# A change to a kernel

A Trainium2 kernel in raw Bass. Each change is traced through the code before it is run; then its result is given, and at the end why.

## The inputs

From the reference program:

~~~python
kernel_name = 'mk_recurrent_d1_jaxref_r4_d57f1f'
~~~

The reference program's inputs, by name, type and shape:

~~~text
L0_attn_hidden_states: float32 [1, 2048, 512]
L0_attn_W_qkv: float32 [512, 4096]
L0_attn_W_z: float32 [512, 2048]
L0_attn_W_b: float32 [512, 16]
L0_attn_W_a: float32 [512, 16]
L0_attn_conv_w: float32 [4096, 4]
L0_attn_dt_bias: float32 [16]
L0_attn_A_log: float32 [16]
L0_attn_norm_weight: float32 [128]
L0_attn_W_out: float32 [2048, 512]
L0_ffn_gate_w: float32 [8, 512]
L0_ffn_w1: float32 [8, 512, 2048]
L0_ffn_b1: float32 [8, 2048]
L0_ffn_w2: float32 [8, 2048, 512]
L0_ffn_b2: float32 [8, 512]
~~~

## The kernel

This version passes the check below. Parts that the changes do not touch are left out, as marked.

~~~python
from contextlib import ExitStack
import concourse.bass as bass
import numpy as np
from concourse import mybir
P = 128
T, D = 2048, 512
KEY_HEADS, HEADS, HD = 8, 16, 128
KW = 4
EXPERTS, DFF, TOP = 8, 2048, 2
LN_EPS, L2_EPS, RMS_EPS = 1e-5, 1e-6, 1e-6
NT = T // P
ND = D // P
SB = 512
NSB = T // SB
CPS = SB // P
# ... lines 16 to 29 left out
NU = KEY_HEADS * NSB
# ... lines 31 to 33 left out
TPX = NT // XPARTS
GATES = ((0, CPS), (CPS, NT))
FP = 8
FW = DFF // FP
NF = FW // P
FPARTS = [(k, f) for k in range(TOP) for f in range(FP)]
BLOCKS = [(n, sb) for n in range(len(FPARTS)) for sb in range(NSB)]
# ... lines 41 to 66 left out
ffn_bias ffn_bias1 ffn_raw0 ffn_raw1 wo_raw og_in0 og_in1 og_in2 x_res0 x_res1 out0 out1
# ... lines 68 to 75 left out
up_hi gelu ffn_hi gate_tanh wo_hi ogT_hi
h_lo acc0 acc gate wo_scaled ogT_lo gated
ffn_lo wo_lo out_sum
up down turned s_sum
""".split()
def build(nc, x, small_w, group_w, conv_w, dt_bias, a_log, norm_w, w_out, w1, b1, w2, b2, const, where, og_dram, out):
    f32, f32r, u32 = mybir.dt.float32, mybir.dt.float32r, mybir.dt.uint32
    ALU, ACT, AX = mybir.AluOpType, mybir.ActivationFunctionType, mybir.AxisListType
    MUL, ADD, SUB = ALU.mult, ALU.add, ALU.subtract
    top = ExitStack()
    with top:
        S_ = {n: top.enter_context(nc.semaphore(n)) for n in SEMAPHORES}
        def alloc(ctx, name, free, dtype=f32, side="left"):
            return ctx.enter_context(nc.sbuf_tensor(name, [P, *free], dtype, side=side))
        bank = [top.enter_context(nc.psum_tensor(f"bank{i}", [P, 512], f32)) for i in range(8)]
        eg_dram = nc.dram_tensor("eg_dram", (NT, HEADS, P), f32, kind="Internal").ap()
        dec_dram = nc.dram_tensor("dec_dram", (NT, HEADS, P), f32, kind="Internal").ap()
# ... lines 93 to 100 left out
        rw = alloc(top, "rw", [TOP, NT])
# ... lines 102 to 119 left out
        neg_beta = alloc(att, "neg_beta", [NT, HEADS])
        decay = alloc(att, "decay", [NT, HEADS])
        remain = alloc(att, "remain", [NT, HEADS])
        total = alloc(att, "total", [NT, HEADS])
# ... lines 124 to 137 left out
        x_in = alloc(p1, "x_in", [NT, D])
        stats = alloc(p1, "stats", [NT, 6])
        moments = alloc(p1, "moments", [NT, 2])
        rstd = alloc(p1, "rstd", [NT])
# ... lines 142 to 146 left out
        y, w, s, acc = (alloc(p1, f"tmp{i}", [NT, HEADS]) for i in range(4))
        beta = alloc(p1, "beta", [NT, HEADS])
        g = alloc(p1, "g", [NT, HEADS])
        eg = alloc(p1, "eg", [NT, HEADS])
        rows = alloc(p1, "rows", [4, P])
        ab = alloc(p1, "ab", [NT, NAB])
# ... lines 153 to 159 left out
        picked = alloc(p1, "picked", [NT, EXPERTS])
        lmax = alloc(p1, "lmax", [NT])
        lsum = alloc(p1, "lsum", [NT])
# ... lines 163 to 176 left out
        S = alloc(p2b, "S", [REP, HD])
# ... lines 178 to 195 left out
        gate_acc = alloc(top, "gate_acc", [NT, D])
        early = ExitStack()
        bias2 = alloc(early, "bias2", [TOP, D])
        early.close()
        wo_hi = [alloc(top, f"wo_hi{m}", [HEADS // WO, D], f32r) for m in range(WO // 2)]
# ... lines 201 to 265 left out
        def tensor(pe):
# ... lines 267 to 309 left out
            def project(b, kind):
                gr, sb = b // NSB, b % NSB
# ... lines 312 to 343 left out
            def project_z(st, c):
                b = st - 1
                gr, sb = b // NSB, b % NSB
# ... lines 347 to 441 left out
            def chain_keys(b, i):
# ... lines 443 to 445 left out
                if b % NSB == 0 and i == 0:
                    pe.wait_ge(S_["S_zero"], b // NSB + 1)
# ... lines 448 to 581 left out
            def down(j):
                n, sb = BLOCKS[j]
                hb = j % 2
                for c in range(CPS):
# ... lines 586 to 590 left out
                    if i >= 4:
                        pe.wait_ge(S_["acc"], i - 3)
# ... lines 593 to 595 left out
                    r.then_inc(S_["down"], 1)
# ... lines 597 to 608 left out
            def finish(t):
# ... lines 610 to 613 left out
                else:
                    pe.wait_ge(S_["acc"], (NBLK - 1) * CPS + tb + 1)
# ... lines 616 to 648 left out
            for t in range(12, NT):
# ... lines 650 to 662 left out
            for j in range(NBLK):
# ... lines 664 to 669 left out
                down(j)
            for t in range(NT):
                if t + 1 < NT:
                    turn_og(t + 1)
                finish(t)
        def scalar(act):
# ... lines 676 to 718 left out
            def routes():
                for k in range(TOP):
                    act.wait_ge(S_["router"], 1)
                    act.activation(rw[:, k, :], rw[:, k, :], ACT.Exp).then_inc(S_["exp_steps"], 1)
            def split_weights(n):
                gr, (kind, part) = n // len(PARTS), PARTS[n % len(PARTS)]
                act.wait_ge(S_[f"w_raw{n % 2}"], 16 * (n // 2 + 1))
                if gr and kind == "z":
                    act.wait_ge(S_["z_proj"], gr * NSB * CPS)
                elif gr:
                    act.wait_ge(S_[f"proj_{kind}"], gr * NSB)
                act.copy(w_hi[kind][:, :, part * P:(part + 1) * P], w_raw[:, n % 2, :, :]).then_inc(S_["w_hi"], 1)
            def tap(b, kind):
                gr, sb = b // NSB, b % NSB
# ... lines 733 to 848 left out
            def attention_step(st):
                ahead, now, turned, chain = is_block(st + 1), is_block(st), is_block(st - 1), is_block(st - 2)
                group = st // NSB
# ... lines 852 to 863 left out
                if now and st and st % NSB == 0:
# ... lines 865 to 905 left out
                if now and st % NSB == 2 and group + 1 < KEY_HEADS:
# ... lines 907 to 916 left out
                if now and st and st % NSB == 0:
# ... lines 918 to 925 left out
            def split_ffn(n, m):
                i = 2 * n + m - 1
                act.wait_ge(S_[f"ffn_raw{i % 2}"], 16 * (i // 2 + 1))
                if n >= 2:
                    if m == 1:
                        act.wait_ge(S_["up"], (n - 1) * NSB * NF)
                    else:
                        act.wait_ge(S_["down"], (n - 1) * NSB * CPS)
                act.copy(fw[m, "hi", n % 2][:, :], raw[:, i % 2, :]).then_inc(S_["ffn_hi"], 1)
            def up_gelu(i):
                j, ft = i // NF, i % NF
                k, f = FPARTS[BLOCKS[j][0]]
# ... lines 938 to 943 left out
            def up_high(i):
                j, ft = i // NF, i % NF
                if j >= 2 and ft == 0:
                    act.wait_ge(S_["down"], (j - 1) * CPS)
                act.wait_ge(S_["gelu"], i + 1)
                act.copy(h_hi[:, j % 2, ft, :], hid[:, i % 2, :]).then_inc(S_["up_hi"], 1)
            def up(j):
                for i in range(j * NF, (j + 1) * NF):
                    up_gelu(i)
                    up_high(i)
            def gate_tanh(t):
                act.wait_ge(S_["acc"], (len(FPARTS) - 1) * NT + t + 1)
                if t:
                    act.wait_ge(S_["gate"], t)
                act.activation(th3[:, :], gate_acc[:, t, :], ACT.Tanh, scale=0.5).then_inc(S_["gate_tanh"], 1)
            def split_out(m):
                act.wait_ge(S_["wo_scaled"], m + 1)
                if m == 2:
                    act.wait_ge(S_["down"], (len(FPARTS) - 1) * NSB * CPS)
                elif m == 3:
                    act.wait_ge(S_["up"], NBLK * NF)
                act.copy(wo_hi[m][:, :, :], wo_raw[:, :, :]).then_inc(S_["wo_hi"], 1)
            def turned_og(t):
                tb = t % 2
                for m in range(4):
                    act.wait_ge(S_["turned"], 4 * t + m + 1)
                    if t >= 2 and m == 0:
                        act.wait_ge(S_["s_sum"], t - 1)
                    act.copy(ogT_hi[:, tb, 4 * m:4 * m + 4, :], bank[m][:, :].rearrange("p (h t) -> p h t", h=4)).then_inc(S_["ogT_hi"], 1)
            act.wait_ge(S_["small_weights"], 16)
            act.copy(sw_hi[:, :, :], sw[:, :, :]).then_inc(S_["sw_hi"], 1)
            for t in range(CPS):
                turned_x(t)
            for n in range(2):
                split_weights(n)
            turned_x(4)
            small(0)
            turned_x(5)
            small_in(0)
            exponents(0)
            turned_x(6)
            tap(0, "k")
            turned_x(7)
            tap(0, "q")
            rates(0)
            turned_x(8)
            turned_x(9)
            silu(0, "k")
            silu(0, "q")
            squares_q(0)
            for n in range(2, 4):
                split_weights(n)
            small(1)
            turned_x(10)
            small_in(1)
            turned_x(11)
            tap(1, "k")
            tap(1, "q")
            for n in range(4, len(PARTS)):
                split_weights(n)
            for t in range(12, 14):
                turned_x(t)
            silu(1, "k")
            silu(1, "q")
            for t in range(14, NT):
                turned_x(t)
            small(2)
            small_in(2)
            tap(0, "v0")
            small(3)
            small_in(3)
            exponents(1)
            rates(1)
            routes()
            for st in range(1, NU + 2):
                attention_step(st)
            up_high(0)
            up_gelu(1)
            up_high(1)
            for j in range(NBLK):
                n, sb = BLOCKS[j]
                if sb == 0 and n + 1 < len(FPARTS):
                    split_ffn(n + 1, 1)
                if sb == 1 and n + 1 < len(FPARTS):
# ... lines 1028 to 1034 stand in the diff
                if n == len(FPARTS) - 1 and sb == 0:
                    split_out(2)
                if n == len(FPARTS) - 1 and sb == 2:
# ... lines 1038 to 1048 stand in the diff
                for t in range(q * TPX, (q + 1) * TPX):
                    dve.bn_stats(stats[:, t, :], x_in[:, t, :]).then_inc(S_["stats"], 1)
                    dve.wait_ge(S_["stats"], 2 * t + 1)
                    dve.bn_aggr(moments[:, t, :], stats[:, t, :]).then_inc(S_["stats"], 1)
                dve.wait_ge(S_["stats"], 2 * (q + 1) * TPX)
                r = slice(q * TPX, (q + 1) * TPX)
                dve.tensor_scalar(rstd[:, r], moments[:, r, 1], LN_EPS, None, ADD).then_inc(S_["var"], 1)
            def normalise(t):
                dve.wait_ge(S_["rstd"], t // TPX + 1)
                dve.tensor_scalar(x_in[:, t, :], x_in[:, t, :], moments[:, t, 0:1], rstd[:, t:t + 1], SUB, MUL).then_inc(S_["xn"], 1)
            def low_part(t):
                dst = slice(t * P, (t + 1) * P)
                dve.wait_ge(S_["xn_hi"], t + 1)
                dve.tensor_tensor(xn_lo[:, :, dst], turn_bank(t)[:, :].rearrange("p (k c) -> p k c", k=ND), xn_hi[:, :, dst].bitcast(f32), SUB).then_inc(S_["xn_lo"], 1)
            steps = 0
            def gate_step(i):
                nonlocal steps
                steps += 1
                i.then_inc(S_["softplus_steps"], 1)
                dve.wait_ge(S_["softplus_steps"], steps)
            def gate_start(p):
                r = slice(*GATES[p])
                dve.wait_ge(S_["ab_in"], (1, NSB)[p])
                dve.tensor_tensor(y[:, r, :], a_[:, r, :], bc_heads(dtb, r.stop - r.start), ADD).then_inc(S_["beta"], 1)
                dve.wait_ge(S_["beta"], 4 * p + 1)
                gate_step(dve.tensor_scalar(g[:, r, :], y[:, r, :], 0.0, None, ALU.max))
            def score_parts():
                dve.reduce_sum(score_part[:, :], lg.rearrange("p t e -> p e t"), AX.X).then_inc(S_["score_parts"], 1)
            def gate_series(p):
                r = slice(*GATES[p])
                dve.wait_ge(S_["exp_steps"], EXP_Y[p])
                gate_step(dve.tensor_scalar(s[:, r, :], w[:, r, :], 2.0, None, ADD))
                gate_step(dve.reciprocal(s[:, r, :], s[:, r, :]))
                gate_step(dve.tensor_tensor(s[:, r, :], w[:, r, :], s[:, r, :], MUL))
                gate_step(dve.tensor_tensor(w[:, r, :], s[:, r, :], s[:, r, :], MUL))
                gate_step(dve.tensor_scalar(acc[:, r, :], w[:, r, :], 1.0 / (2 * SERIES + 1), None, MUL))
                for k in range(SERIES, 1, -1):
                    gate_step(dve.scalar_tensor_tensor(acc[:, r, :], acc[:, r, :], 1.0 / (2 * k - 1), w[:, r, :], ADD, MUL))
                gate_step(dve.scalar_tensor_tensor(acc[:, r, :], acc[:, r, :], 1.0, s[:, r, :], ADD, MUL))
                gate_step(dve.scalar_tensor_tensor(acc[:, r, :], acc[:, r, :], 2.0, g[:, r, :], MUL, ADD))
                dve.scalar_tensor_tensor(g[:, r, :], acc[:, r, :], -1.0, bc_heads(arate, r.stop - r.start), MUL, MUL).then_inc(S_["softplus"], 1)
                dve.wait_ge(S_["exp_steps"], EXP_B[p])
                dve.tensor_scalar(beta[:, r, :], beta[:, r, :], 1.0, None, ADD).then_inc(S_["beta"], 1)
                dve.wait_ge(S_["beta"], 4 * p + 2)
                dve.reciprocal(beta[:, r, :], beta[:, r, :]).then_inc(S_["beta"], 1)
                dve.wait_ge(S_["beta"], 4 * p + 3)
                dve.tensor_scalar(neg_beta[:, r, :], beta[:, r, :], -1.0, None, MUL).then_inc(S_["beta"], 1)
            def router():
                so, n = S_["router_steps"], 0
                def step(i):
                    nonlocal n
                    n += 1
                    i.then_inc(so, 1)
                    dve.wait_ge(so, n)
                dve.wait_ge(S_["constants1"], 16)
                dve.wait_ge(S_["scores_sum"], 1)
                step(dve.tensor_copy(scores[:, :], bank[7][:, 448:448 + EXPERTS]))
                step(dve.max(best[:, :], scores[:, :]))
                step(dve.max_index(expert[:, :], best[:, :], scores[:, :]))
                step(dve.tensor_copy(expert_f[:, :], expert[:, :]))
                for k in range(TOP):
                    step(dve.tensor_scalar(pick[:, k, :], C["iota"], expert_f[:, k:k + 1], None, ALU.is_equal))
                    step(dve.tensor_tensor(picked[:, :, :], lg, pick[:, k:k + 1, :].to_broadcast([P, NT, EXPERTS]), MUL))
                    step(dve.reduce_sum(rw[:, k, :], picked[:, :, :], AX.X))
                step(dve.tensor_tensor(lmax[:, :], rw[:, 0, :], rw[:, 1, :], ALU.max))
                step(dve.tensor_tensor(rw[:, 0, :], rw[:, 0, :], lmax[:, :], SUB))
                dve.tensor_tensor(rw[:, 1, :], rw[:, 1, :], lmax[:, :], SUB).then_inc(S_["router"], 1)
                dve.wait_ge(S_["exp_steps"], EXP_LOGIT)
                step(dve.tensor_tensor(lsum[:, :], rw[:, 0, :], rw[:, 1, :], ADD))
                step(dve.reciprocal(lsum[:, :], lsum[:, :]))
                step(dve.tensor_tensor(rw[:, 0, :], rw[:, 0, :], lsum[:, :], MUL))
                dve.tensor_tensor(rw[:, 1, :], rw[:, 1, :], lsum[:, :], MUL).then_inc(S_["router"], 1)
            def convolve(b, kind):
                gr = b // NSB
                n = ORDER.index(kind)
                cv = cvx[kind]
                dve.wait_ge(S_[f"tap_{kind}"], b + 1)
                for j in range(1, KW):
                    if j > 1:
                        dve.wait_ge(S_[f"conv_{kind}"], CONV * b + j - 1)
                    at = slice(KW - 1 - j, KW - 1 - j + SB)
                    dve.scalar_tensor_tensor(cv[:, at], P_BANK[kind][:, :], taps[:, 4 * gr + n, j:j + 1], cv[:, at], MUL, ADD).then_inc(S_[f"conv_{kind}"], 1)
            def scan(b, c):
                dve.wait_ge(S_[f"eg{c // 2}"], 16 * (b + 1))
                dve.tensor_tensor_scan(E[:, c, :], E[:, c, :], C["ident2"], 0.0, MUL, ADD).then_inc(S_["E"], 1)
            def key_norms(st, half):
                b, bb = st, st % 4
                gr, sb = b // NSB, b % NSB
# ... lines 1137 to 1145 left out
                for i in range(2):
                    c = 2 * half + i
                    dve.scalar_tensor_tensor(Cn(b, REP * c), KQ_BANK[half][:, i * 2 * P:i * 2 * P + P], 1.0, C["ident"], MUL, MUL,
# ... lines 1149 to 1151 left out
                dve.tensor_scalar(norms[:, bb, r2], norms[:, bb, r2], L2_EPS, None, ADD).then_inc(S_["nk_eps"], 1)
# ... lines 1153 to 1155 left out
                dve.tensor_tensor(c_neg[:, bb, r2, :], neg_beta[:, cg, h0:h0 + REP],
                                  inv_n[:, r2].rearrange("p (c o) -> p c o", o=1).to_broadcast([P, 2, REP]), MUL).then_inc(S_["c_neg"], 1)
                dve.wait_ge(S_["c_neg"], n)
                dve.tensor_tensor(c_rem[:, bb, r2, :], c_neg[:, bb, r2, :], remain[:, cg, h0:h0 + REP], MUL).then_inc(S_["c_rem"], 1)
            def pairs(st, c):
# ... lines 1161 to 1166 left out
                for h in range(REP):
                    r = dve.scalar_tensor_tensor(CnPT(b, REP * c + h), ps, c_neg[:, bb, c, h:h + 1], twice(E[:, c, h * P:(h + 1) * P], 2), MUL, MUL)
                r.then_inc(S_["CP"], 1)
            def query_norms(st):
                bb = st % 4
                dve.wait_ge(S_["q_sq"], st + 1)
                dve.tensor_scalar(q_sq[:, bb, :], q_sq[:, bb, :], L2_EPS, RMS_EPS * HD, ADD, MUL).then_inc(S_["q_eps"], 1)
# ... lines 1174 to 1184 left out
            def chain_R(b, i):
                n = CPS * b + i
                cg, h0 = b % NSB * CPS + i, REP * (b // NSB)
# ... lines 1188 to 1192 left out
                for h in range(REP):
                    r = dve.scalar_tensor_tensor(R[:, h, :], bank[K_BANK][:, h * HD:(h + 1) * HD], decay[:, cg, h0 + h:h0 + h + 1],
                                                 v_tok[:, b % 2, i, h * HD:(h + 1) * HD], MUL, SUB)
# ... lines 1196 to 1201 left out
            def chain_S(b, i):
                n = CPS * b + i
                cg, h0 = b % NSB * CPS + i, REP * (b // NSB)
                dve.wait_ge(S_["state_add"], n + 1)
                for h in range(REP):
                    r = dve.scalar_tensor_tensor(S[:, h, :], S[:, h, :], total[:, cg, h0 + h:h0 + h + 1], bank[K_BANK][:, h * HD:(h + 1) * HD], MUL, ADD)
                r.then_inc(S_["S"], 1)
                if i == CPS - 1 and (b + 1) % NSB == 0 and b + 1 < NU:
                    zero_state(b + 1)
            def variance(p):
                b, half = p // 2, p % 2
                m3 = ms[:, half, :].rearrange("p (c h) -> p c h", c=2)
                dst = norms[:, (b + 2) % 4, CPS:2 * CPS].rearrange("p (c h) -> p c h", c=2) if half == 0 else m3
                qe = q_sq[:, b % 4, 2 * half:2 * half + 2].rearrange("p (c o) -> p c o", o=1).to_broadcast([P, 2, REP])
                dve.wait_ge(S_["squares"], 2 * p + 2)
                dve.wait_ge(S_["q_eps"], b + 1)
                dve.scalar_tensor_tensor(dst, m3, 1.0 / HD, qe, MUL, ADD).then_inc(S_["ms"], 1)
            def gated(p):
                b, half = p // 2, p % 2
                scale = roots[:, (b + 2) % 4, CPS:2 * CPS] if half == 0 else ms[:, half, :]
                dve.wait_ge(S_["factor"], p + 1)
                dve.wait_ge(S_["z_gate"], CPS * b + 2 * half + 2)
                if p >= 2:
                    dve.wait_ge(S_[f"og_out{p % 2}"], 16 * (p // 2))
                for i in range(2):
                    for h in range(REP):
                        at = (REP * i + h) * HD
                        r = dve.scalar_tensor_tensor(og[:, p % 2, i, h, :], bank[O_BANK[p % 2]][:, at:at + HD], scale[:, REP * i + h:REP * i + h + 1],
                                                     z_gate[:, b % 2, 2 * half + i, h * HD:(h + 1) * HD], MUL, MUL)
                r.then_inc(S_["og"], 1)
            def attention_step(st):
                ahead, now, turned, chain, gone = is_block(st + 1), is_block(st), is_block(st - 1), is_block(st - 2), is_block(st - 3)
                if now:
                    key_norms(st, 0)
                if chain:
                    chain_R(st - 2, 0)
                if gone:
                    variance(2 * (st - 3) + 1)
                if now:
                    pairs(st, 0)
                    pairs(st, 1)
                if gone:
                    gated(2 * (st - 3) + 1)
                if now:
                    key_norms(st, 1)
                if chain:
                    chain_S(st - 2, 0)
                if now:
                    pairs(st, 2)
                    pairs(st, 3)
                if chain:
                    chain_R(st - 2, 1)
                if turned:
                    convolve(st - 1, "v1")
                if chain:
                    chain_S(st - 2, 1)
                if now:
                    query_norms(st)
                if ahead:
                    convolve(st + 1, "k")
                if chain:
                    chain_R(st - 2, 2)
                    variance(2 * (st - 2))
                if ahead:
                    scan(st + 1, 0)
                    scan(st + 1, 1)
                if chain:
                    chain_S(st - 2, 2)
                if ahead:
                    convolve(st + 1, "q")
                if turned:
                    diagonal(st - 1)
                if chain:
                    chain_R(st - 2, 3)
                    gated(2 * (st - 2))
                if ahead:
                    scan(st + 1, 2)
                    scan(st + 1, 3)
                if now and st % NSB == 2 and st // NSB + 1 < KEY_HEADS:
                    for n in range(2):
                        split_weights((st // NSB + 1) * len(PARTS) + n)
                if chain:
# ... lines 1284 to 1291 stand in the diff
                hb = j % 2
                for ft in range(NF):
                    i = j * NF + ft
                    dve.wait_ge(S_["up_hi"], i + 1)
                    dve.tensor_tensor(h_lo[:, hb, ft, :], hid[:, i % 2, :], h_hi[:, hb, ft, :].bitcast(f32), SUB).then_inc(S_["h_lo"], 1)
            def down(j):
                n, sb = BLOCKS[j]
# ... lines 1299 to 1311 stand in the diff
            def scale_out(m):
                dve.wait_ge(S_["ffn_bias"], 48)
                dve.wait_ge(S_["wo_raw"], 16 * (m + 1))
                dve.tensor_scalar(wo_raw[:, :, :], wo_raw[:, :, :], nw[:, 0:1], None, MUL).then_inc(S_["wo_scaled"], 1)
            def turned_og(t):
                tb = t % 2
                for m in range(4):
                    hs = slice(4 * m, 4 * m + 4)
                    dve.wait_ge(S_["ogT_hi"], 4 * t + m + 1)
                    dve.tensor_tensor(ogT_lo[:, tb, hs, :], bank[m][:, :].rearrange("p (h t) -> p h t", h=4), ogT_hi[:, tb, hs, :].bitcast(f32), SUB).then_inc(S_["ogT_lo"], 1)
            def finish(t):
                tb = t % 2
                dve.wait_ge(S_["s_sum"], t + 1)
                if t >= 2:
                    dve.wait_ge(S_[f"out{tb}"], 16 * (t // 2))
                else:
                    dve.wait_ge(S_["ffn_lo"], 2 * len(FPARTS))
                dve.scalar_tensor_tensor(y_out[:, tb, :], bank[4 + tb][:, :], 0.5, gate_acc[:, t, :], MUL, MUL).then_inc(S_["gated"], 1)
            def normalise_part(q):
                for t in range(q * TPX, (q + 1) * TPX):
                    normalise(t)
            def low_parts(q):
                for t in range(q * TPX, (q + 1) * TPX):
                    low_part(t)
            stats_of(0)
            stats_of(1)
            normalise_part(0)
            stats_of(2)
            normalise_part(1)
            low_parts(0)
            normalise_part(2)
            low_parts(1)
            for n in range(2):
                split_weights(n)
            stats_of(3)
            normalise_part(3)
            low_parts(2)
            dve.wait_ge(S_["gate_in"], 48)
            gate_start(0)
            stats_of(4)
            gate_series(0)
            normalise_part(4)
            low_parts(3)
            convolve(0, "k")
            convolve(0, "q")
            stats_of(5)
            normalise_part(5)
            low_parts(4)
            stats_of(6)
            normalise_part(6)
            low_parts(5)
            dve.wait_ge(S_["exp_sum"], 3)
            dve.wait_ge(S_["beta"], 4)
            key_norms(0, 0)
            scan(0, 0)
            scan(0, 1)
            pairs(0, 0)
            pairs(0, 1)
            key_norms(0, 1)
            scan(0, 2)
            scan(0, 3)
            pairs(0, 2)
            pairs(0, 3)
            query_norms(0)
            convolve(1, "k")
            stats_of(7)
            normalise_part(7)
            low_parts(6)
            convolve(1, "q")
            low_parts(7)
            convolve(0, "v0")
            gate_start(1)
            score_parts()
            gate_series(1)
            router()
            for c in range(CPS):
                scan(1, c)
            dve.wait_ge(S_["exp_sum"], 6)
            dve.wait_ge(S_["router"], 2)
            dve.wait_ge(S_["beta"], 8)
            zero_state(0)
            for st in range(1, NU + 3):
                attention_step(st)
            up(0)
            for j in range(NBLK):
# ... lines 1397 to 1403 stand in the diff
                if n == 14 and sb == 2:
                    scale_out(2)
                if n == len(FPARTS) - 1 and sb == 2:
# ... lines 1407 to 1421 stand in the diff
                r = slice(q * TPX, (q + 1) * TPX)
                pool.wait_ge(S_["var"], q + 1)
                pool.tensor_tensor(rstd[:, r], rstd[:, r], neg_half_pow[:, 0:TPX], ALU.pow).then_inc(S_["rstd"], 1)
            def clear_inverse():
                pool.wait_ge(S_["xT"], 9)
                pool.memset(VT[:, :, :, :], 0.0)
                pool.memset(V64[:, :, :], 0.0)
            def lengths(b):
                pool.wait_ge(S_["nk_eps"], 2 * b + 2)
                pool.tensor_tensor(roots[:, b % 4, 0:CPS], norms[:, b % 4, 0:CPS], half_pow, ALU.pow).then_inc(S_["k_len"], 1)
            def lengths_and_factor(b):
                if is_block(b):
                    pool.wait_ge(S_["nk_eps"], 2 * b + 2)
                if b >= 4:
                    pool.wait_ge(S_["v_tok"], 2 * (b - 4) + 2)
                pool.wait_ge(S_["ms"], 2 * (b - 2) + 1)
                at = slice(0 if is_block(b) else CPS, 2 * CPS)
                pool.tensor_tensor(roots[:, b % 4, at], norms[:, b % 4, at], powers[:, at], ALU.pow).then_inc(S_["factor"], 1)
            def decayed_query(n):
                b, i = n // CPS, n % CPS
                pool.wait_ge(S_[f"dec{n % 2}"], 16 * (n // 2 + 1))
                pool.wait_ge(S_["act_q"], b + 1)
                if n >= 2:
                    pool.wait_ge(S_["queries"], n - 1)
                pool.tensor_tensor(qd[:, n % 2, :, :], twice(kqT[:, b % KQ_LIFE, i, 1, :]), decb[:, n % 2, :].rearrange("p (h t) -> p h t", h=REP), MUL).then_inc(S_["qd"], 1)
            def factor(p):
                pool.wait_ge(S_["ms"], p + 1)
                pool.tensor_tensor(ms[:, p % 2, :], ms[:, p % 2, :], neg_half_pow, ALU.pow).then_inc(S_["factor"], 1)
            def eliminate(b, first, last):
                vb = b % 2
                if first == 0:
                    pool.wait_ge(S_["a_in"], 16 * (b + 1))
                    pool.wait_ge(S_[f"begin{vb}"], 16 * (b // 2 + 1))
                for j in range(first, last):
                    n, m = B32 - 1 - j, j // SPLIT + 1
                    at = slice(j * B32 + j + 1, (j + 1) * B32)
                    step = SOLVES * b + j
                    if step:
                        pool.wait_ge(S_["solve_step"], step)
                    column = A_in[:, at].rearrange("p (o i) -> p o i", o=1).to_broadcast([P, m, n])
                    pool.tensor_tensor(prod[:, 0:m, 0:n], column, V[:, vb, 0:m, j:j + 1].to_broadcast([P, m, n]), MUL).then_inc(S_["product"], 1)
                    pool.wait_ge(S_["product"], step + 1)
                    pool.tensor_tensor(V[:, vb, 0:m, j + 1:B32], V[:, vb, 0:m, j + 1:B32], prod[:, 0:m, 0:n], ADD).then_inc(S_["solve_step"], 1)
            def split_weights(n):
                gr, (kind, part) = n // len(PARTS), PARTS[n % len(PARTS)]
                cols = slice(part * P, (part + 1) * P)
                pool.wait_ge(S_["w_hi"], n + 1)
                pool.tensor_tensor(w_lo[kind][:, :, cols], w_raw[:, n % 2, :, :], w_hi[kind][:, :, cols].bitcast(f32), SUB).then_inc(S_["w_lo_vz"], 1)
            def attention_step(st):
                now, turned, chain, gone = is_block(st), is_block(st - 1), is_block(st - 2), is_block(st - 3)
                def next_query(i):
                    n = CPS * (st - 2) + i + 1
                    if 0 <= n < NCHUNK:
                        decayed_query(n)
                next_query(0)
                if gone:
                    factor(2 * (st - 3) + 1)
                if turned:
                    eliminate(st - 1, 20, 28)
                next_query(1)
                if turned:
                    eliminate(st - 1, 28, SOLVES)
                next_query(2)
                if now and st and st % NSB == 0:
                    for n in range(2, 4):
                        split_weights(st // NSB * len(PARTS) + n)
                if now:
                    eliminate(st, 0, 8)
                if st == NU:
                    split_ffn(0, 1)
                if chain:
                    lengths_and_factor(st)
                elif now:
                    lengths(st)
                if now:
                    eliminate(st, 8, 12)
                next_query(3)
                if st == NU:
                    split_ffn(0, 2)
                if now:
                    eliminate(st, 12, 20)
                if now and st and st % NSB == 0:
                    for n in range(4, len(PARTS)):
                        split_weights(st // NSB * len(PARTS) + n)
# ... lines 1506 to 1512 left out
            def finish(t):
# ... lines 1514 to 1516 left out
                pool.tensor_tensor(y_out[:, tb, :], y_out[:, tb, :], x_res[:, tb, :], ADD).then_inc(S_["out_sum"], 1)
# ... lines 1518 to 1537 left out
            for n in range(1, len(FPARTS)):
# ... lines 1539 to 1546 left out
            for t in range(NT):
                finish(t)
        def sync(sp):
# ... lines 1550 to 1560 left out
            def load_growth(b, half):
                gr, sb = b // NSB, b % NSB
# ... lines 1563 to 1567 left out
            def load_decay(n):
                b, c = n // CPS, n % CPS
                gr, sb = b // NSB, b % NSB
# ... lines 1571 to 1606 left out
            def store(p):
                b, half = p // 2, p % 2
                gr, sb = b // NSB, b % NSB
# ... lines 1610 to 1613 left out
            def attention_step(st):
                ahead, now, turned, chain, gone = is_block(st + 1), is_block(st), is_block(st - 1), is_block(st - 2), is_block(st - 3)
                group = st // NSB
# ... lines 1617 to 1626 left out
                if now and st % NSB == 3 and group + 1 < KEY_HEADS:
# ... lines 1628 to 1640 left out
                if now and st and st % NSB == 0:
# ... lines 1642 to 1645 left out
                if now and st % NSB == 1 and group + 1 < KEY_HEADS:
# ... lines 1647 to 1659 left out
            def load_ffn(n, m, index):
                k, f = FPARTS[n]
# ... lines 1662 to 1681 left out
            def load_x(t):
                if t >= 2:
                    sp.wait_ge(S_["out_sum"], t - 1)
                else:
                    sp.wait_ge(S_["ffn_lo"], 2 * len(FPARTS))
# ... lines 1687 to 1721 left out
            store_rates(2, 2 * CPS, NT)
# ... lines 1723 to 1728 left out
            for k in range(TOP):
                sp.dma_start(bias2[:, k, :], b2[bass.ds(index[k], 1), :].rearrange("e n -> (e n)").partition_broadcast(P)).then_inc(S_["ffn_bias"], 16)
            sp.dma_start(nw[:, :], norm_w.rearrange("(p o) -> p o", o=1)).then_inc(S_["ffn_bias"], 16)
# ... lines 1732 to 1734 left out
            for n in range(1, len(FPARTS)):
# ... lines 1736 to 1749 left out
            for t in range(NT):
                if t + OG_BUFS < NT:
# ... lines 1752 to 1754 left out
                if t + 2 < NT:
                    load_x(t + 2)
            sp.wait_ge(S_["out0"], 16 * NT // 2)
            sp.wait_ge(S_["out1"], 16 * NT // 2)
# ... lines 1759 to 1807 left out
~~~

## The check

Each version is built for the chip and then run in the instruction-level simulator with its race detector on. The run must end, and the outputs must be finite and agree with the reference within bounds. A version can fail by a data race, a semaphore race, a deadlock, NaN or inf, wrong values, a read of memory that it has not written, or a refusal by the build. The simulator fills memory that was never written with NaN and refuses most reads of bytes that still belong to an earlier tile.

## Change 1, to the kernel above

~~~diff
--- before.py
+++ after.py
@@ -1028,7 +1028,7 @@
                     split_ffn(n + 1, 2)
                 if j + 1 < NBLK:
                     up(j + 1)
-                if n == 8 and sb == 3:
+                if n == 9 and sb == 0:
                     split_out(0)
                 if n == 10 and sb == 3:
                     split_out(1)
@@ -1038,11 +1038,14 @@
                     split_out(3)
                 if j == NBLK - 1:
                     turned_og(0)
-                if n == len(FPARTS) - 1:
+                if n == len(FPARTS) - 1 and sb < NSB - 1:
                     for c in range(CPS):
                         gate_tanh(sb * CPS + c)
             for t in range(1, NT):
                 turned_og(t)
+                if t == 1:
+                    for c in range(CPS):
+                        gate_tanh((NSB - 1) * CPS + c)
         def vector(dve):
             def stats_of(q):
                 dve.wait_ge(S_[f"x{q}"], 16)
@@ -1284,8 +1287,8 @@
                     chain_S(st - 2, 3)
                 if now:
                     convolve(st, "v0")
-            def start_gate(t):
-                dve.tensor_scalar(gate_acc[:, t, :], bias2[:, 0, :], rw[:, 0, t:t + 1], None, MUL).then_inc(S_["acc0"], 1)
+            def add_bias(t):
+                dve.scalar_tensor_tensor(gate_acc[:, t, :], bias2[:, 0, :], rw[:, 0, t:t + 1], gate_acc[:, t, :], MUL, ADD).then_inc(S_["acc0"], 1)
                 dve.wait_ge(S_["acc0"], 2 * t + 1)
                 dve.scalar_tensor_tensor(gate_acc[:, t, :], bias2[:, 1, :], rw[:, 1, t:t + 1], gate_acc[:, t, :], MUL, ADD).then_inc(S_["acc0"], 1)
             def up(j):
@@ -1299,13 +1302,19 @@
                 k, f = FPARTS[n]
                 for c in range(CPS):
                     t = sb * CPS + c
+                    dve.wait_ge(S_["down"], j * CPS + c + 1)
                     if n == 0:
-                        start_gate(t)
+                        dve.tensor_scalar(gate_acc[:, t, :], bank[4 + c][:, :], rw[:, k, t:t + 1], None, MUL).then_inc(S_["acc"], 1)
+                        continue
+                    dve.wait_ge(S_["acc"], (n - 1) * NT + t + 1)
+                    if n > 1 + t // 2:
                         dve.wait_ge(S_["acc0"], 2 * t + 2)
-                    else:
-                        dve.wait_ge(S_["acc"], (n - 1) * NT + t + 1)
-                    dve.wait_ge(S_["down"], j * CPS + c + 1)
                     dve.scalar_tensor_tensor(gate_acc[:, t, :], bank[4 + c][:, :], rw[:, k, t:t + 1], gate_acc[:, t, :], MUL, ADD).then_inc(S_["acc"], 1)
+                    if n == 1 + t // 2:
+                        if t == 0:
+                            dve.wait_ge(S_["ffn_bias"], 48)
+                        dve.wait_ge(S_["acc"], n * NT + t + 1)
+                        add_bias(t)
             def gate(t):
                 dve.wait_ge(S_["gate_tanh"], t + 1)
                 dve.scalar_tensor_tensor(gate_acc[:, t, :], th3[:, :], 1.0, gate_acc[:, t, :], ADD, MUL).then_inc(S_["gate"], 1)
@@ -1397,7 +1406,7 @@
                 n, sb = BLOCKS[j]
                 if j + 1 < NBLK:
                     up(j + 1)
-                if n == 8 and sb == 2:
+                if n == 9 and sb == 0:
                     scale_out(0)
                 if n == 10 and sb == 2:
                     scale_out(1)
@@ -1407,15 +1416,16 @@
                     scale_out(3)
                 if j == NBLK - 1:
                     turned_og(0)
-                if j == 0:
-                    dve.wait_ge(S_["ffn_bias"], 48)
                 down(j)
-                if n == len(FPARTS) - 1:
+                if n == len(FPARTS) - 1 and sb < NSB - 1:
                     for c in range(CPS):
                         gate(sb * CPS + c)
             for t in range(NT):
                 if t + 1 < NT:
                     turned_og(t + 1)
+                if t == 0:
+                    for c in range(CPS):
+                        gate((NSB - 1) * CPS + c)
                 finish(t)
         def gpsimd(pool):
             def root(q):
~~~

### Trace

1. The diff, hunk by hunk.
   - ACT: `split_out(0)` moves from block (n=8, sb=3) to (9, 0). It waits on `wo_scaled`, writes `wo_hi[0]` and increments `wo_hi`.
   - ACT tail: `gate_tanh` for t=12..15 moves from the last block to after `turned_og(1)`. It touches `th3`, `gate_acc` and `gate_tanh`.
   - DVE: `start_gate` becomes `add_bias`, which adds both bias rows in place and increments `acc0` twice.
   - DVE `down`: n=0 writes `gate_acc[t]` straight from `bank[4 + c]`, and the bias comes in at n = 1 + t//2.
   - DVE: `scale_out(0)` moves from (8, 2) to (9, 0).
   - DVE: the `ffn_bias` wait at j=0 goes. One is added before `add_bias(0)`.
   - DVE tail: `gate(12..15)` moves to after `turned_og(1)`, ahead of `finish(0)`.

2. Counts of `acc`. Each (n, t) increments it once, so after block n, tile t, the value is n*16+t+1.
   - At n=0, t=0 the `tensor_scalar` makes it 1, and `continue` skips the rest.
   - At n=1, t=0 the wait is for 1, the accumulate makes 17, and the new wait is `n * NT + t + 1` = 17.
   - At n=15, t=15 the wait is for 240 and the result is 256.
   
   PE's `pe.wait_ge(S_["acc"], i - 3)` sees the same numbers. The increment still follows the bank read at n=0, so a bank is not handed back early.

3. Counts of `acc0`. Condition n == 1 + t//2 gives n=1: t=0,1; n=2: t=2,3; n=8: t=14,15. The tiles therefore come in rising order. `add_bias(t)` starts with 2t increments, waits for 2t+1 and ends at 2t+2. `if n > 1 + t // 2` then waits for 2t+2 before the next accumulate into that slice. For t=0 this starts at n=2; for t=15 it starts at n=9, before the last n=15. No trip needs a value that only a later instruction gives.

4. Values and operands. At n=0 every t is written before it is read. The total is the sum of `rw*down` plus `rw0*b2[0] + rw1*b2[1]`, as before; only the order of fp32 additions changes. The new `tensor_scalar` has one PSUM input, a `[P, 1]` scalar in SBUF and an SBUF output. `add_bias` reads only SBUF. The Trainium skill's PSUM page allows VectorE one tensor input from PSUM, which these respect. Same-engine read-after-write needs a wait, by the VectorE page: `acc` before the first bias add, `acc0` 2t+1 between the two, and `acc0` 2t+2 before the next accumulate supply all three.

5. Is `bias2` overwritten while it is still needed? `early.close()` precedes `wo_hi`, so `wo_hi[0]` can take `bias2`'s bytes. The last read is the second instruction of `add_bias(15)`, in block (8, 3). `scale_out(0)` is now at (9, 0), later in DVE program order. ACT writes `wo_hi[0]` only after `act.wait_ge(S_["wo_scaled"], m + 1)`. No explicit `acc0` 32 wait stands between, but VectorE is a strict FIFO and its next operation starts after the pipe drains, so a later instruction's completion covers the earlier read. The kernel leans on the same thing where one `r.then_inc` covers several DVE instructions. Leaving the split at (8, 3) would have been too early; both halves moved.

6. Is `bias2` read before it is loaded? Two loads and `nw` give 3*16 = 48. `dve.wait_ge(S_["ffn_bias"], 48)` at t=0, n=1 precedes `add_bias(0)`; later tiles follow it in DVE order.

7. What else did the removed j=0 wait order? `gate_acc` may lie on bytes of attention buffers, and the first write used to follow `ffn_bias` 48. It now follows `down` >= 1, which implies that ACT's `h_hi`, DVE's `h_lo` and earlier PE work are over. DVE's own attention work is earlier in its queue. Whether an outstanding store reads bytes under `gate_acc` depends on allocation and `sp` lines left out. No printed line shows such an overlap, so this remains a risk and not a finding.

8. Can the moved split deadlock? ACT at (9, 0) runs `split_ffn(10, 1)`, then `up(37)`, then `split_out(0)`. DVE at (9, 0) runs `up(37)`, then `scale_out(0)`, before `down(36)`. `up(37)` needs `h_hi` of block 37, which ACT produces before its wait. ACT's `up_high` for j=37 needs `down` >= 36*CPS, meaning blocks through 35, which depends on nothing after `split_out(0)`.
   
   `split_ffn(10, 1)` now comes before `split_out(0)`. If `sp` waits for `wo_hi` 1 before issuing that load, the two would block each other. The `sp` loop body (1736 to 1749) is left out. The second `wo_raw` is wanted only at (10, 2), so nothing printed forces that order.

9. Tail order.
   - DVE: `turned_og(0)`, `down(63)`, `turned_og(1)`, `gate(12..15)`, `finish(0)`.
   - ACT: `turned_og(0)`, `turned_og(1)`, `gate_tanh(12..15)`, `turned_og(2)`.
   - PE: `down(63)`, `turn_og(1)`, `finish(0)`.
   
   `turned_og(1)` needs PE's turn, which can follow `down(63)` and DVE's earlier `turned_og(0)`. `gate_tanh(12)` waits for `acc` 253, given in `down(63)`, and `gate` 12, given in block (15, 2). `gate(12)` waits for `gate_tanh` 13. The pairs then alternate to 16, and no printed line on PE's path waits for `gate`. No cycle appears.

10. Does `finish` read a gated tile in time? `finish(0)` reads tile 0, gated in (15, 0). Tiles 12 to 14 are chained through ACT's `gate` waits. For tile 15, `gate(15)` precedes `turned_og(2)` and later ones in DVE's FIFO, so `turned_og(15)`'s `ogT_lo` increments cover it; PE's `finish(15)` waits for those before it raises `s_sum`, and DVE's `finish(15)` waits for `s_sum` 16, which closes it. `th3` now lives past `turned_og(1)`. `y_out` is still first written after the gates, and `turned_og(0)` already wrote `ogT_hi` while `th3` was to be used. No printed line puts a new tenant on `th3`.

11. Weighing. No printed fault survives. The riskiest new access is ACT's write of `wo_hi[0]` over `bias2`. It is closed by `scale_out(0)` coming after `add_bias(15)` on DVE and by the `wo_scaled` wait. What remains is the unseen `sp` order (a deadlock) and the tenants under `gate_acc` (a race). The version is expected to pass.

Verdict before the run: it passes the check (chance of passing: 69 in 100).

### Result

The version passed the check. It also gave the right result on a Trainium2 chip.

## Why change 1 passed

A near version failed with a data race:

~~~text
RaceCondition: Single-core race (core 0)
READ(bias2) without proper synchronization with prior op WRITE(wo_hi0) which is Activation instruction #2023, but this READ is only synchronized with Activation instructions through #2022.
Prior Instruction I-19708 : ACT TensorCopy wait:S[wo_scaled]>=1 out=[dt.float32r@wo_hi0_set:[[2048, 128], [1, 2048]]] in=[dt.float32@wo_raw_set:[[2048, 128], [1, 2048]]]  update:S[wo_hi]++1
[cut]
~~~

From that version to this one:

~~~diff
--- before.py
+++ after.py
@@ -1029,5 +1029,5 @@
                 if j + 1 < NBLK:
                     up(j + 1)
-                if n == 8 and sb == 3:
+                if n == 9 and sb == 0:
                     split_out(0)
                 if n == 10 and sb == 3:
@@ -1407,5 +1407,5 @@
                 if j + 1 < NBLK:
                     up(j + 1)
-                if n == 8 and sb == 2:
+                if n == 9 and sb == 0:
                     scale_out(0)
                 if n == 10 and sb == 2:
~~~

The easiest place to break was the memory shared by `bias2` and `wo_hi[0]`: `early.close()` frees `bias2` just before `wo_hi` is allocated, and the near version's message shows that the two conflict. In the unchanged kernel the bias was read only at `n == 0`, long before block (8, 3). The change moves those reads to n = 1 + t//2, so tiles 14 and 15 read `bias2` in block (8, 3).

In the near version DVE ran `scale_out(0)` at (8, 2), before those reads. ACT's `wo_scaled` wait could then be met and `split_out(0)` could write `wo_hi[0]` at (8, 3) with the reads still to come. The message says just that: a READ of `bias2` not synchronized with the WRITE of `wo_hi0`, an ACT TensorCopy that waits on `S[wo_scaled]>=1`. The reader is not named; likely it is `add_bias(14)` or `add_bias(15)`.

Here `if n == 9 and sb == 0:` puts `scale_out(0)` after `add_bias(15)` in DVE's queue, and `act.wait_ge(S_["wo_scaled"], m + 1)` carries that order to ACT. The rule comes from the code's order and semaphore plus the VectorE queue being strict FIFO, a skill-page fact; the race-free run agrees. Moving only one of the two calls was not run.

The trace in hindsight. The forecast was right, and step 5 decided it: it found the `bias2`/`wo_hi[0]` overlap, the last read in `add_bias(15)` and the `wo_scaled` wait, and it said that the split at (8, 3) would come too early, which the near run bears out.

Step 5 overstates one thing: "its next operation starts after the pipe drains". The Trainium skill's VectorE page adds that a next operation that is not held starts earlier. FIFO order still puts the read ahead of `scale_out(0)`.

The recounted semaphore values (17, 240, 256, 253, 48, `acc0` 32) are right.

Steps 7 and 8 rested on left-out allocation and `sp` lines; the run showed no race there and no deadlock. Step 9 rested partly on left-out PE lines; the run ended.

To carry over. When reads of a buffer are moved later, and a closed scope lets a later allocation take its bytes, check that the semaphore releasing the new tenant's first write is incremented after the last moved read in the reader's queue.
